# A change to a kernel

A Trainium2 kernel in Tile. Each change is traced through the code before it is run; then its result is given, and at the end why.

## The inputs

From the reference program:

~~~python
kernel_name = 'mk_pixart_seq_d1_seqx_r4_5fe24f'
~~~

The reference program's inputs, by name, type and shape:

~~~text
x: float32 [16, 256, 256]
cond_1024: float32 [16, 256]
ctx_1024: float32 [16, 256, 256]
L0_xcond_W_mod: float32 [256, 1536]
L0_xcond_b_mod: float32 [1536]
L0_xcond_W_qkv: float32 [256, 768]
L0_xcond_b_qkv: float32 [768]
L0_xcond_W_proj: float32 [256, 256]
L0_xcond_b_proj: float32 [256]
L0_xcond_W_qc: float32 [256, 256]
L0_xcond_b_qc: float32 [256]
L0_xcond_W_kvc: float32 [256, 512]
L0_xcond_b_kvc: float32 [512]
L0_xcond_W_cproj: float32 [256, 256]
L0_xcond_b_cproj: float32 [256]
L0_xcond_W_mlp1: float32 [256, 1024]
L0_xcond_b_mlp1: float32 [1024]
L0_xcond_W_mlp2: float32 [1024, 256]
L0_xcond_b_mlp2: float32 [256]
~~~

## The kernel

This version passes the check below. Parts that the changes do not touch are left out, as marked.

~~~python
from collections import defaultdict
from itertools import islice, zip_longest
from contextlib import ExitStack
import concourse.bass as bass
import concourse.tile as tile
from concourse import mybir
from concourse.masks import make_identity
from concourse._compat import with_exitstack
F32 = mybir.dt.float32
F32R = mybir.dt.float32r
AF = mybir.ActivationFunctionType
ALU = mybir.AluOpType
AX = mybir.AxisListType
P = 128
# ... lines 15 to 23 left out
):
    nc = tc.nc
    B, N, H = x.shape
# ... lines 27 to 29 left out
    NT = N // P
# ... lines 31 to 43 left out
    PE = InOrder(nc.tensor, True)
    ACT, DVE, POOL, SP = (InOrder(e, True) for e in (nc.scalar, nc.vector, nc.gpsimd, nc.sync))
    const = ctx.enter_context(tc.tile_pool(name="const", bufs=1))
    work = ctx.enter_context(tc.tile_pool(name="work", bufs=2))
    dram = ctx.enter_context(tc.tile_pool(name="dram", bufs=2, space=bass.MemoryType.DRAM))
    psum = ctx.enter_context(tc.tile_pool(name="psum", bufs=2, space=bass.MemoryType.PSUM))
    LONG, SHORT = "ga", "ring"
# ... lines 51 to 62 left out
    mxs = const.tile([P, 4, 80], F32, name="mxs")
    POOL.memset(mxs, 0.0)
    mxs = [mxs[:, i] for i in range(4)]
# ... lines 66 to 93 left out
    X = {}
    def tok(ap, b):
        return ap[b].rearrange("(t p) h -> p t h", p=P)
    def load_x(b):
        X[b] = work.tile([P, NT, H], F32, tag="x", name=f"x_{b}", bufs=6)
        SP.dma_start(X[b], tok(x, b))
    brow = const.tile([32, P], F32, name="brow")
    def stage(w_ap, c0, name, tag="pt", bufs=5, t=None, q=SP):
        if t is None:
# ... lines 103 to 109 left out
    def split(hi, lo, src, eng=POOL, hp=0):
        (DVE, POOL, ACT)[E_['HP'][hp]].tensor_copy(hi, src) if E_['HP'][hp] < 2 else ACT.copy(hi, src)
        eng.tensor_tensor(lo, src, hi, ALU.subtract)
# ... lines 113 to 128 left out
    gd = dram.tile([B, 4, H], F32, name="gd", bufs=1)
    cd = dram.tile([1, H], F32, name="cd", bufs=1)
    st = psum.tile([P, 2, 512], F32, tag="st", name="st", bufs=1)
    sp = [psum.tile([P, 512], F32, tag=f"s{i}", name=f"s{i}", bufs=1) for i in range(2)]
    spots = []
    def cols(dst, src, rhs, bias, name, stack=False, more=0.0):
        pst = st[:, len(spots) % 2, 2 * B * len(spots):]
        spots.append(name)
# ... lines 137 to 143 left out
        DVE.scalar_tensor_tensor(dst, pst[:, :n * B].rearrange("p (n b) -> p n b", b=B), more,
                                 bias.unsqueeze(2).to_broadcast([P, n, B]), ALU.add, ALU.add)
# ... lines 146 to 151 left out
    def f_load():
        X[0] = work.tile([P, NT, H], F32, tag="x", name="x_0", bufs=6)
        ACT.dma_start(X[0], tok(x, 0))
        for i, r in enumerate((BQKV, BQC)):
# ... lines 156 to 163 left out
    def f_silu():
        ACT.activation(dummy, mhalf, AF.Tanh)
        ACT.activation(th, c_sb, AF.Tanh, scale=0.5)
        DVE.scalar_tensor_tensor(th, th, 1.0, c_sb, ALU.add, ALU.mult)
# ... lines 168 to 173 left out
    def f_brow():
        pst = sp[1][:, :32]
# ... lines 176 to 190 left out
    def f_lo(i):
        w = (Wq, Wk, Wv)[i]
        if i < 2:
            POOL.tensor_tensor(chunks_of(w[1]), apart((wq, wk)[i]), chunks_of(w[0]), ALU.subtract)
        else:
            POOL.tensor_tensor(w[1], wv, w[0], ALU.subtract)
# ... lines 197 to 199 left out
    def f_mod(k):
# ... lines 201 to 205 left out
        DVE.tensor_tensor(cpT[:, 6 + k:8 + k], pst[:, :KC * B].rearrange("p (n b) -> p n b", b=B),
                          bT[:, BMOD + 6 + k:BMOD + 8 + k].unsqueeze(2).to_broadcast([P, KC, B]), ALU.add)
        if k:
            DVE.tensor_scalar(sc1[:, 1], cpT[:, 8:10], 1.0, None, ALU.add)
    def setup_rest():
        gb = work.tile([B, 2, 2, H], F32, tag="pt", name="gb", bufs=5)
        gA, bb = gb[:, 0], gb[:, 1]
# ... lines 213 to 224 left out
        POOL.tensor_tensor(gA[:, 0], gA[:, 0], bb[:, 0], ALU.add)
# ... lines 226 to 230 left out
        POOL.tensor_tensor(gA[:, 1], gA[:, 1], bb[:, 1], ALU.add)
        POOL.tensor_tensor(gA[:, 1], gA[:, 1], gA[:, 0], ALU.mult)
        SP.dma_start(gd[:, 0:2], gA)
# ... lines 234 to 240 left out
        POOL.tensor_tensor(bc, cs, bc, ALU.add)
# ... lines 242 to 246 left out
        split(Wp[0], Wp[1], wp)
        yield
        wqc, wvc = stage(W_qc, 0, "wqc_f", "c", 2), stage(W_kvc, H, "wvc_f", "x1", 6)
        split(chunks_of(Wkc[0]), chunks_of(Wkc[1]), apart(wkc))
        yield
        split(chunks_of(Wqc[0]), chunks_of(Wqc[1]), apart(wqc))
        yield
        split(Wvc[0], Wvc[1], wvc)
        yield
        split(Wcp[0], Wcp[1], wcp)
    class Box:
        pass
    def layernorm(src, name):
        o = Box()
        def stats():
            o.st = work.tile([P, NT, 6], F32, tag="bnst", bufs=4, name=f"st_{name}")
            for t in range(NT):
                DVE.bn_stats(o.st[:, t], src()[:, t])
        def rstd(power=True):
            o.mv = work.tile([P, NT, 2], F32, tag="bnmv", bufs=4, name=f"mv_{name}")
            for t in range(NT):
                DVE.bn_aggr(o.mv[:, t], o.st[:, t])
# ... lines 269 to 271 left out
        def pow():
            POOL.tensor_scalar(o.rs, o.mv[:, :, 1], EPS, None, ALU.add)
            POOL.tensor_tensor(o.rs, o.rs, mhalf, ALU.pow)
        def apply(eng=E_['LN'].get(name[0])):
            o.xn = work.tile([P, NT, H], F32, tag="xn", name=f"xn_{name}", bufs=3)
            for t in range(NT):
                if eng == "act":
                    ACT.activation(o.xn[:, t], src()[:, t], AF.Identity, bias=o.nb[:, t:t + 1],
                                   scale=o.rs[:, t:t + 1])
                elif eng == "dve":
                    DVE.tensor_scalar(o.xn[:, t], src()[:, t], o.mv[:, t, 0:1], o.rs[:, t:t + 1],
                                      ALU.subtract, ALU.mult)
                else:
                    if t == 0:
                        POOL.tensor_scalar(o.st[:, :, 0], o.mv[:, :, 0], -1.0, None, ALU.mult)
                    POOL.tensor_scalar(o.xn[:, t], src()[:, t], o.st[:, t, 0:1], o.rs[:, t:t + 1],
                                       ALU.add, ALU.mult)
        def apply_half(t, eng=POOL):
            if t == 0:
                o.xn = work.tile([P, NT, H], F32, tag="xn", name=f"xn_{name}", bufs=3)
                eng.tensor_scalar(o.xn[:, t], src()[:, t], o.mv[:, t, 0:1], o.rs[:, t:t + 1],
                                   ALU.subtract, ALU.mult)
            else:
                ACT.activation(o.xn[:, t], src()[:, t], AF.Identity, bias=o.nb[:, t:t + 1],
                               scale=o.rs[:, t:t + 1])
        def rstd_bias():
            rstd(False)
            o.nb = work.tile([P, NT], F32, tag="rstd", name=f"nb_{name}", bufs=4)
            DVE.tensor_scalar(o.nb, o.mv[:, :, 0], -1.0, None, ALU.mult)
# ... lines 301 to 303 left out
        def apply_bias():
            o.nb = work.tile([P, NT], F32, tag="rstd", name=f"nb_{name}", bufs=4)
            DVE.scalar_tensor_tensor(o.nb, o.mv[:, :, 0], -1.0, o.rs, ALU.mult, ALU.mult)
        o.apply_half, o.apply_bias = apply_half, apply_bias
        def stat(t):
            if t == 0:
                o.st = work.tile([P, NT, 6], F32, tag="bnst", bufs=4, name=f"st_{name}")
            DVE.bn_stats(o.st[:, t], src()[:, t])
        o.steps, o.pow, o.stat = [stats, rstd, apply], pow, stat
        return o
    def transposed(src, name, scale=None, pool=False):
        o = Box()
        def place(tag=SHORT):
            o.ps = ps_gen(f"psT_{name}", tag)
        def turn(fs=range(KC)):
            if len(fs) == KC:
                place()
            for f in fs:
                for t in range(NT):
                    PE.transpose(o.ps[:, f * N + t * P:f * N + (t + 1) * P],
                                 src()[:, t, f * P:(f + 1) * P], ident)
        def half(h, behind=None):
            rows = slice(64 * h, 64 * h + 64)
            for f in range(KC):
                for t in range(NT):
                    c = f * N + t * P + 64 * h
                    i = PE.transpose(o.ps[:, c:c + 64], src()[rows, t, f * P:(f + 1) * P], ident[rows, rows])
                    if behind is not None:
                        tc.add_manual_dep(i.ins, behind.ins.name, mybir.DependencyInfo(
                            mybir.DependencyClass.Sync, mybir.DependencyReason.DATA), reason="lanes of one bank")
                        behind = None
                    yield i
        o.half = half
        def high():
            hi = work.tile([P, KC, N], F32R, tag="xTh", name=f"xTh_{name}", bufs=4)
            lo = work.tile([P, KC, N], F32R, tag="xTl", name=f"xTl_{name}", bufs=4)
            o.xT = (hi, lo)
            if scale is None:
                ACT.copy(hi.rearrange("p k n -> p (k n)"), o.ps)
            else:
                for f in range(KC):
                    ACT.activation(hi[:, f], o.ps[:, f * N:(f + 1) * N], AF.Identity, scale=scale[f])
        def low():
            hi, lo = o.xT
            if scale is None:
                DVE.tensor_tensor(lo.rearrange("p k n -> p (k n)"), o.ps,
                                  hi.rearrange("p k n -> p (k n)"), ALU.subtract)
            else:
                for f in range(KC):
                    DVE.scalar_tensor_tensor(lo[:, f], o.ps[:, f * N:(f + 1) * N], scale[f],
                                             hi[:, f], ALU.mult, ALU.subtract)
        def full():
            o.y = work.tile([P, KC, N], F32, tag="y", name=f"y_{name}", bufs=1)
            if scale is None:
                ACT.copy(o.y.rearrange("p k n -> p (k n)"), o.ps)
            else:
                for f in range(KC):
                    ACT.activation(o.y[:, f], o.ps[:, f * N:(f + 1) * N], AF.Identity, scale=scale[f])
        def rest_pool():
            hi, lo = o.xT
            POOL.tensor_tensor(lo, o.y, hi, ALU.subtract)
        def low_pool():
            full()
            rest_pool()
        o.full, o.rest_pool, o.place = full, rest_pool, place
        o.parts = [turn, high, low]
        o.low_pool = low_pool
        o.turn, o.high, o.low = turn, high, low_pool if pool else low
# ... lines 372 to 386 left out
    def lane(o, half):
        rows = slice(half * 64, half * 64 + 64)
        for low in (False, True):
            for f in range(2):
                for k in range(KC):
                    for a, b in (((1, 0),) if low else ((0, 0), (0, 1))):
                        xT, W = o.src.xT, o.W
                        x_, w_ = xT[a][rows, k], W[b][rows, k]
                        if o.tok:
                            x_ = x_[:, f * P:(f + 1) * P]
                        else:
                            w_ = w_[:, f * P:(f + 1) * P]
                        i = PE.matmul(o.ps[:, f * N:(f + 1) * N], *((x_, w_) if o.tok else (w_, x_)),
                                      start=o.fresh, stop=(half == 1 and low and k == KC - 1),
                                      skip_group_check=True)
                        if half and o.behind:
                            tc.add_manual_dep(i.ins, o.behind.ins.name, mybir.DependencyInfo(
                                mybir.DependencyClass.Sync, mybir.DependencyReason.DATA), reason="lanes of one bank")
                            o.behind = None
                        o.fresh = False
                        yield i
    def begin_of(x, tag=None):
        x.ps, x.fresh, x.behind = ps_gen(f"ps_{x.name}", tag or (LONG if x.tok else SHORT)), True, None
    def side_by_side(x, y):
        return [lane(o, half) if o else iter(()) for half, o in enumerate((x, y))]
# ... lines 412 to 417 left out
    def run(steps, n=12):
        for _ in islice(steps, n):
            pass
    def to_stack(W, src, bias, dst, which, name):
# ... lines 422 to 424 left out
        def first():
            o.ps = ps_gen(f"ps_{name}", SHORT)
            mm3(o.ps[:, 0:N], W, 0, src.xT)
        def third():
            mm3(o.ps[:, N:], W, 1, src.xT)
        def second():
            third()
            high()
        def high():
            o.hi = work.tile([P, KC, N], F32R, tag="qkh", name=f"h_{name}", bufs=3)
            for f in range(KC):
                i = ACT.activation(o.hi[:, f], o.ps[:, f * N:(f + 1) * N], AF.Identity, bias=bias[f])
                if f == 0:
                    o.copied = i
        def low():
            if name == "k0":
                gap(work, 64, "gap_l")
            o.lo = work.tile([P, KC, N], F32R, tag="qkl", name=f"l_{name}", bufs=3)
            if name == "k0":
                gap(work, 192 + 128, "gap_mx")
            for f in range(KC):
                DVE.scalar_tensor_tensor(o.lo[:, f], o.ps[:, f * N:(f + 1) * N], bias[f], o.hi[:, f],
                                         ALU.add, ALU.subtract)
        def low_pool():
            o.lo = work.tile([P, KC, N], F32R, tag="qkl", name=f"l_{name}", bufs=3)
            y = work.tile([P, KC, N], F32, tag="y", name=f"y_{name}", bufs=1)
            for f in range(KC):
                ACT.activation(y[:, f], o.ps[:, f * N:(f + 1) * N], AF.Identity, bias=bias[f])
            POOL.tensor_tensor(o.lo, y, o.hi, ALU.subtract)
        def send(part, q=SP):
            row = (0, 3 - lo_row, lo_row)[part]
            q.dma_start(dst[row:row + 4 * 31 + 1:4].bitcast(F32), (o.hi if part < 2 else o.lo).bitcast(F32))
        def send_some(part, gs, q=SP):
            row, src = (0, 3 - lo_row, lo_row)[part], o.hi if part < 2 else o.lo
            for g in gs:
                q.dma_start(dst[row:row + 4 * 31 + 1:4, 2 * g:2 * g + 2].bitcast(F32),
                            src[g:g + 4 * 31 + 1:4].bitcast(F32))
# ... lines 462 to 471 stand in the diff
        o.parts = [first, second, low]
        o.third = third
        o.low_pool = low_pool
        o.high, o.low = high, low
        o.send_high = lambda: [send(part) for part in range(2)]
        o.send_low = lambda: send(2)
        o.steps = [first, second]
        return o
    def to_v(W, src, vt, name):
        o = Box()
        o.W, o.src, o.tok, o.name = W, src, True, f"v_{name}"
        def first():
            o.ps = ps_gen(f"psv_{name}", LONG)
            mm3_tok(o.ps[:, 0:H], src.xT, 0, W)
        def second():
            mm3_tok(o.ps[:, H:], src.xT, 1, W)
            keep()
        def keep():
            ACT.copy(vt[:, :, :, 0:2 * HD:2], o.ps.rearrange("p (t h i) -> p t h i", t=NT, h=NH))
        o.steps = [first, second]
        o.keep = keep
        return o
    X1 = {}
    G = {}
    X2d = dram.tile([B, N, H], F32, name="x2d", bufs=1)
    def load(u):
        if u.kind == "s":
            load_x(u.b)
        else:
            u.ct = work.tile([P, NT, H], F32, tag="c", name=f"c_{u.b}")
            SP.dma_start(u.ct, tok(ctxt, u.b))
    def bc_t(ap):
        return ap.unsqueeze(1).to_broadcast([P, NT, H])
    def build_pre(u):
        b = u.b
        if u.kind == "s":
            ln = layernorm(lambda: X[b], f"s{b}")
            u.ln = [ln]
            T = transposed(lambda: ln.xn, f"s{b}", [sc1[:, 0, f, b:b + 1] for f in range(KC)])
            u.T = [T]
            u.K = to_stack(Wk, T, [bqkv[:, 2 + f, b:b + 1] for f in range(KC)], u.k, 1, f"k{b}")
            u.Q = to_stack(Wq, T, [bqkv[:, f, b:b + 1] for f in range(KC)], u.q, 0, f"q{b}")
            u.V = to_v(Wv, T, u.v, f"s{b}")
        else:
# ... lines 516 to 520 left out
            u.T = [Tc, Tx]
            u.K = to_stack(Wkc, Tc, [bP[:, 1, 1, f:f + 1] for f in range(KC)], u.k, 1, f"kc{b}")
            u.Q = to_stack(Wqc, Tx, [bP[:, 1, 0, f:f + 1] for f in range(KC)], u.q, 0, f"qc{b}")
            u.V = to_v(Wvc, Tc, u.v, f"c{b}")
    def build_post(u):
        b, name = u.b, f"{u.kind}{u.b}"
        W = Wp if u.kind == "s" else Wcp
        o = Box()
        def begin():
            if u.kind == "c":
                return
            G[b] = work.tile([P, 2, H], F32, tag="g", name=f"g_{b}", bufs=3)
            SP.dma_start(G[b].rearrange("p a h -> p (a h)"),
                         gd[b, 0:2].rearrange("a h -> (a h)").partition_broadcast(P))
        def gate():
            if u.kind == "c":
                return
            o.xg = work.tile([P, NT, H], F32, tag="xg", name=f"xg_{b}")
            POOL.tensor_tensor(o.xg, X[b], bc_t(G[b][:, 1]), ALU.add)
# ... lines 540 to 550 left out
        def recip():
            DVE.reciprocal(o.S, o.S)
# ... lines 553 to 561 left out
        def high(eng=POOL):
            aT.xT = [work.tile([P, KC, N], F32R, tag=f"xT{c}", name=f"xT{c}_a{name}", bufs=4) for c in "hl"]
            eng.tensor_copy(aT.xT[0], o.U)
        def low(eng=POOL):
            eng.tensor_tensor(aT.xT[1], o.U, aT.xT[0], ALU.subtract)
        def proj(t, tag=SHORT):
            if t == 0:
                o.ps = ps_gen(f"psP_{name}", tag)
            mm3_tok(o.ps[:, t * H:(t + 1) * H], aT.xT, t, W)
        def end():
            t1 = work.tile([P, NT, H], F32, tag="t1", name=f"t1_{name}")
            o.t1 = t1
            ACT.copy(t1.rearrange("p t h -> p (t h)"), o.ps)
        def add():
            t1 = o.t1
            if u.kind == "s":
                POOL.tensor_tensor(t1, t1, bc_t(G[b][:, 0]), ALU.mult)
                X1[b] = work.tile([P, NT, H], F32, tag="x1", name=f"x1_{b}", bufs=6)
                POOL.tensor_tensor(X1[b], o.xg, t1, ALU.add)
            else:
                POOL.tensor_tensor(t1, t1, X1[b], ALU.add)
                o.out = t1
        def store():
            if u.kind == "c":
                SP.dma_start(tok(X2d, b), o.out)
        o.W, o.src, o.tok, o.name = W, aT, True, f"P_{name}"
        o.begin, o.gate, o.proj, o.end, o.add, o.store = begin, gate, proj, end, add, store
        o.pull, o.recip, o.spread, o.back, o.norm, o.high, o.low = pull, recip, spread, back, norm, high, low
        o.added = False
        u.post = o
    def heads(g):
        return [(par, 2 * g + j) for j in range(2) for par in range(2)]
    turn_of_s = [0]
    def s_tile(u, g, par, t, bank=None, home=sp):
        for j in range(2):
            yield PE.matmul((home[par] if home is sp else home[:, par])[:, j * N:(j + 1) * N],
                            u.q[par * 64:par * 64 + 63, 2 * g + j, t * P:(t + 1) * P],
                            u.k[par * 64:par * 64 + 63, 2 * g + j, :], start=True, stop=True)
    def maxima(u, e, par, home=sp):
        mx, a = place_of_max(u, e // 2)
        DVE.tensor_reduce(mx[:, par, a, e % 2], (home[par] if home is sp else home[:, par])
                          .rearrange("p (j n) -> p j n", j=2), AX.X, ALU.max)
    def place_of_max(u, g):
        four = lambda w: w[:, :16].rearrange("p (r a t) -> p r a t", r=2, a=4)
        if u.n == 0 and g < 4:
            return four(mxs[2 + g // 2]), slice(2 * (g % 2), 2 * (g % 2) + 2)
        if g in (1, 2):
            return four(mxs[u.n % 2]), slice(2 * g - 2, 2 * g)
        w = mxs[2 + (u.n - (g == 0)) % 2][:, :16].rearrange("p (i r a t) -> p i r a t", i=2, r=2, a=2)
        return w[:, int(g == 0)], slice(0, 2)
    def m_part(u, hf):
        pst = ps_gen(f"psm_{u.n}_{hf}", SHORT)[:16, :P]
        PE.transpose(pst, mxs[2 + hf][:, :16], ident)
# ... lines 615 to 618 left out
    def m_row(pst, *parts, late=False):
        m = work.tile([16, P], F32R, tag="m", name="m", bufs=1)
        ACT.mul(m[:pst.shape[0]], pst, -1.0)
        row, sends = 0, []
        for u, pair, n in parts:
            sends.append(lambda u=u, pair=pair, n=n, row=row: SP.dma_start(
# ... lines 625 to 629 left out
    def t_part(u, pair, par):
        for c in range(NT):
            PE.matmul(st[:, par, c * N:(c + 1) * N],
                      u.k[par * 64:par * 64 + 64, pair, c * P:(c + 1) * P],
                      u.q[par * 64:par * 64 + 64, pair, :], start=True, stop=True)
# ... lines 635 to 651 left out
    def bank_of(u, g):
        banks[u.n, g] = ps_gen(f"o_{u.n}_{g}", "gb" if g else "ga")
    def begin_o(u, g):
        if u.at_g != g:
# ... lines 656 to 658 left out
            u.po = banks[u.n, g].rearrange("p (g n) -> p g n", g=2)
    def av_part(u, g):
        if g % 2 == 0:
            begin_o(u, g)
        for c in range(NT):
            for h in range(4):
                par, pair = h // 2, 2 * g + h % 2
                PE.matmul(u.po[h * 32:(h + 1) * 32, g % 2], u.v[:, c, par * 8 + pair], u.pt[pair][:, par, c],
                          start=(c == 0), stop=(c == NT - 1), tile_position=(0, h * 32))
    def o_out(u, half):
        if True:
            if half == 0:
                u.oT = work.tile([P, 2, 2, N], F32, tag="oT", name=f"oT_{u.n}", bufs=1)
            ACT.copy(u.oT[:, half].rearrange("p g n -> p (g n)"), u.po.rearrange("p g n -> p (g n)"))
    AHEAD = 5
    seq = [("s", b) for b in range(AHEAD)]
    for b in range(B):
        if b + AHEAD < B:
            seq.append(("s", b + AHEAD))
        seq.append(("c", b))
    units = []
    for n, (kind, b) in enumerate(seq):
        u = Box()
        u.n, u.kind, u.b = n, kind, b
# ... lines 683 to 686 left out
        units.append(u)
    nu = len(units)
    M = {}
    order = [0] + list(range(2, B)) + [1]
    def mlp_load(b):
        m = M[b] = Box()
# ... lines 693 to 696 left out
    def mlp_bias(b):
        POOL.tensor_tensor(M[b].xt, M[b].xt, bc_t(cb), ALU.add)
    def mlp_stats(b):
        M[b].ln.steps[0]()
        M[b].ln.steps[1]()
    def mlp_apply(b):
        M[b].ln.steps[2]("pool" if b < 2 else "dve")
    def mlp_residual(b):
        m = M[b]
        m.g = work.tile([P, 2, H], F32, tag="g", name=f"gm_{b}", bufs=3)
        SP.dma_start(m.g.rearrange("p a h -> p (a h)"),
                     gd[b, 2:4].rearrange("a h -> (a h)").partition_broadcast(P))
        m.xg = work.tile([P, NT, H], F32, tag="xg", name=f"xmg_{b}")
        DVE.tensor_tensor(m.xg, m.xt, bc_t(m.g[:, 1]), ALU.add)
    def mlp_T(b):
        m = M[b]
        pst = m.ps = ps_gen(f"psT_m{b}", SHORT if b < 3 else LONG)
# ... lines 714 to 717 left out
    def mlp_xT(b, f):
        m = M[b]
# ... lines 720 to 722 left out
        y, (hi, lo), src = m.y, m.xT, m.ps[:, f * N:(f + 1) * N]
        DVE.tensor_scalar(y[:, f], src, sc1[:, 1, f, b:b + 1], cpT[:, 6 + f, b:b + 1], ALU.mult, ALU.add)
        if b not in E_['DV']:
            ACT.activation(hi[:, f], src, AF.Identity, bias=cpT[:, 6 + f, b:b + 1], scale=sc1[:, 1, f, b:b + 1])
        elif f == KC - 1:
            DVE.tensor_copy(hi, y)
        if f == KC - 1:
            (DVE if b else POOL).tensor_tensor(lo, y, hi, ALU.subtract)
# ... lines 731 to 737 left out
    def mlp_first(b, c, park=None):
        ph = ps_gen(f"ph_{b}_{c}", SHORT).rearrange("p (j n) -> p j n", j=2)
        for j in range(2):
            mm3(ph[:, j], W1, 2 * c + j, M[b].xT)
        if park is not None:
# ... lines 743 to 746 left out
            for j in range(2):
                f = BM1 + 2 * c + j
                if b or c == NCH - 1:
                    DVE.tensor_scalar(kept[:, j], ph[:, j], bT[:, f:f + 1], None, ALU.add)
                else:
                    ACT.activation(kept[:, j], ph[:, j], AF.Identity, bias=bT[:, f:f + 1])
            ph = kept
        M[b].h[c] = ph
    def mlp_ahead(b, c):
        ph = M[b].h.pop(c)
# ... lines 757 to 761 left out
        POOL.tensor_tensor(hl, hf, hh, ALU.subtract)
        M[b].hT[c] = (hh, hl)
        yield
    def mlp_gelu(b, c):
        if c in M[b].hT:
            return
        ph = M[b].h.pop(c)
# ... lines 769 to 771 left out
        for dst in (hf, hh):
# ... lines 773 to 775 left out
            for j in range(2):
                f = BM1 + 2 * c + j
                ACT.activation(dst[:, j], ph[:, j], AF.Gelu_apprx_tanh, bias=bT[:, f:f + 1])
        POOL.tensor_tensor(hl, hf, hh, ALU.subtract)
        M[b].hT[c] = (hh, hl)
    def mlp_second(b, c):
        m = M[b]
        hT = m.hT.pop(c)
        if c == 0:
            m.po = [(st[:, t, :H] if order.index(b) % 2 else sp[t][:, :H]) for t in range(NT)]
        for t in range(NT):
            mm3_tok(m.po[t], hT, t, [W2[0][:, 2 * c:2 * c + 2], W2[1][:, 2 * c:2 * c + 2]],
# ... lines 788 to 790 left out
        elif c == NCH - 1:
            t1 = work.tile([P, NT, H], F32, tag="t1", name=f"mt_{b}")
            for t in range(NT):
                DVE.tensor_tensor(t1[:, t], m.po[t], m.g[:, 0], ALU.mult)
            y = work.tile([P, NT, H], F32, tag="x1", name=f"y_{b}", bufs=6)
            DVE.tensor_tensor(y, m.xg, t1, ALU.add)
            SP.dma_start(tok(out, b), y)
    def mlp_last(b):
        m = M[b]
        t1 = work.tile([P, NT, H], F32, tag="t1", name=f"mt_{b}")
        y = work.tile([P, NT, H], F32, tag="x1", name=f"y_{b}", bufs=6)
        for t in range(NT):
            DVE.tensor_tensor(t1[:, t], m.po[t], m.g[:, 0], ALU.mult)
            DVE.tensor_tensor(y[:, t], m.xg[:, t], t1[:, t], ALU.add)
# ... lines 805 to 808 left out
    def mlp_w1():
        wf = []
        SP.dma_start(cb, cd[0].partition_broadcast(P))
        for j in range(4):
            wf.append(stage(W_mlp1, j * H, f"w1_{j}", "x", 6))
            yield
        for j in range(4):
            c = slice(j * H, (j + 1) * H)
            split(W1[0][:, :, c], W1[1][:, :, c], wf[j], hp=1)
            yield
    def mlp_w2():
# ... lines 820 to 825 left out
        for j in range(4):
            wf.append(work.tile([P, 2, H], F32, tag="x", name=f"w2_{j}", bufs=6))
# ... lines 828 to 833 left out
        DVE.tensor_tensor(gB[:, 0], pst[:B, :H], bb[:, 0], ALU.add)
        POOL.tensor_tensor(gB[:, 1], bb[:, 1], gB[:, 0], ALU.mult)
        SP.dma_start(gd[:, 2:4], gB)
        for j, t in enumerate(wf):
            yield
            split(W2[0][:, 2 * j:2 * j + 2], W2[1][:, 2 * j:2 * j + 2], t, hp=2)
# ... lines 840 to 842 left out
    at = defaultdict(list)
    w1, w2, rest = mlp_w1(), mlp_w2(), setup_rest()
    u0, u1 = units[:2]
    def one_rows(i, q=SP):
        for par in range(2):
            q.dma_start(qks[i][1][par * 64 + 63:par * 64 + 64].bitcast(F32), ones)
    u2 = units[2]
    word = {}
    for n, v in (("0", u0), ("1", u1), ("2", u2)):
        for c in "KQV":
            o = getattr(v, c)
            for k, f in zip("abc", o.steps):
                word[c + n + k] = f
        for k, f in zip("abc", v.ln[0].steps):
            word["L" + n + k] = f
        word["L" + n + "n"] = v.ln[0].rstd_bias
        word["L" + n + "f"] = lambda v=v: (v.ln[0].apply_bias(), v.ln[0].apply_half(0, DVE), v.ln[0].apply_half(1))
        word["L" + n + "e"] = lambda v=v: v.ln[0].steps[2]("act")
        word["T" + n + "a"] = lambda v=v: (v.T[0].turn(), v.T[0].high())
        word["T" + n + "b"] = v.T[0].low
    for n, v in (("0", u0), ("1", u1), ("2", u2)):
        word["T" + n + "t"], word["T" + n + "h"], word["T" + n + "l"] = v.T[0].parts
        word["T" + n + "p"] = v.T[0].low_pool
        for c in "KQ":
            o = getattr(v, c)
            word[c + n + "l"] = o.parts[2]
            word[c + n + "m"], word[c + n + "h"] = o.third, o.high
            word[c + n + "p"] = o.low_pool
            for q, k in enumerate("xys"):
# ... lines 872 to 876 left out
    for n in range(2):
        for i in range(16):
            word[f"s{n}.{i}"] = lambda n=n, i=i: in_turn(s_tile(units[n], i // 4, i // 2 % 2, i % 2))
# ... lines 880 to 884 left out
    for n in range(3):
        for h, c in enumerate("qk"):
            for e, q in (("", DVE), ("p", POOL)):
# ... lines 888 to 891 left out
    for n in range(40):
        word[f"b{n}"] = lambda n=n: busy(n, sp[0])
        word[f"d{n}"] = lambda n=n: busy(n, ps_gen("ps_warm", SHORT))
        word[f"c{n}"] = lambda n=n: busy(n, st[:, 1])
    for n in (2, 3, 4):
        word[f"ld{n}"] = lambda n=n: load(units[n])
    u3 = units[3]
    for k, f in zip("abpc", (u3.ln[0].steps[0], lambda: u3.ln[0].steps[1](False), u3.ln[0].pow, u3.ln[0].steps[2])):
        word["L3" + k] = f
    word["ldm"], word["cpm0"], word["cpm2"] = f_mod_load, lambda: f_mod(0), lambda: f_mod(2)
    word["M0"] = lambda: m_part(u0, 0)
    word["rest"] = lambda: next(rest, None)
    word["vone"] = lambda: [POOL.memset(v[:, :, :, 1:2 * HD:2], 1.0) for v in vts]
    for n, f in (("load", f_load), ("silu", f_silu), ("turn", f_turn), ("brow", f_brow),
                 ("scale", f_scale), ("shift", f_shift)):
        word[n] = f
    for i in range(3):
        for n, f in (("b", f_b), ("hi", f_hi), ("lo", f_lo)):
            word[n + "qkv"[i]] = lambda f=f, i=i: f(i)
    for w in E_['PRE'].split():
        word[w]()
    for p, ws in E_['SL'].items():
        at[p] += [word[w] for w in ws.split()]
    ACT.on, POOL.on, SP.on = E_['ON']
    at_end = defaultdict(list)
    def end(p, f, *a):
        at_end[p // 16 - 1, p % 16].append(lambda: f(*a))
    for b, ps in enumerate(E_['M']):
        for p, f in zip(ps, (mlp_load, mlp_bias, mlp_stats, mlp_apply, mlp_T, mlp_x0, mlp_x1)):
            end(p, f, b)
    for c, p in enumerate(E_['E']):
        end(p, mlp_first, 0, c, ((2, 0), (2, 1), ("x1", 6), (0, 0))[c])
    for c, p in enumerate(E_['H']):
        end(p, mlp_first, 1, c, (("c", 2), ("x1", 6))[c // 2])
    def unit(n):
        return units[n] if 0 <= n < nu else None
    held = {}
    def after(a, b):
# ... lines 930 to 939 stand in the diff
        return [(cost, x.step)] * n
    def do(f, *a):
        return [(0.0, lambda: f(*a))]
    def weave(*sides):
        at_, sides = [0.0, 0.0], [list(s) for s in sides]
        while any(sides):
            i = min((i for i in range(2) if sides[i]), key=lambda i: at_[i])
            cost, f = sides[i].pop(0)
            f()
            at_[i] += cost
    def mark(x, key):
        held[key] = SP.nop()
        after(held[key], x.last)
    def mark_half(x, o):
        if o:
            mark(x, "half")
            o.behind = held["half"]
    def maxima_of(v, e, par):
        if v:
            maxima(v, e, par)
    def staged(v, e):
        s = scores(v, e)
        return [some(s[par], 2) + do(maxima_of, v, e, par) for par in range(2)]
    def spare(n, gate=True):
        p1, _, p3 = (v and v.post for v in map(unit, (n - 1, n - 2, n - 3)))
        if p3 and not p3.added:
            p3.add()
        if p1 and gate:
            p1.gate()
# ... lines 969 to 975 stand in the diff
    def turns(bank, w):
        def one():
            m = m_half(w, bank, 1)
            held["M"] = SP.nop()
            after(held["M"], m)
# ... lines 981 to 986 stand in the diff
            in_turn(*[s_tile(v, k // 2, par, k % 2, par, home) for par in range(2)])
            if home is sp:
                for par in range(2):
                    maxima(v, k, par)
            else:
                mx, a = place_of_max(v, k // 2)
                DVE.tensor_reduce(mx[:, :, a, k % 2], st.rearrange("p r (j n) -> p r j n", j=2), AX.X, ALU.max)
            return
        cur, prev, nxt = unit(n), unit(n - 1), unit(n + 1)
        q2, q3, q4 = (v if v and v.n >= m else None
                      for v, m in zip(map(unit, (n + 2, n + 3, n + 4)), (1, 2, 3)))
        p1, p2, p3 = (v and v.post for v in map(unit, (n - 1, n - 2, n - 3)))
        alone = n > nu - 3
        lc = q4 if q4 and q4.kind == "c" else None
        ls = q4 if q4 and q4.kind == "s" else None
        lx = q3 if q3 and q3.kind == "c" else None
        late = lc and lc.b in (0, B - 1)
        shared = 6 < n < nu - 4
        first = n == 0
        PV = None if alone else q2 and q2.V if first else p2
        T0, T1 = q3 and q3.T[0], lx and lx.T[1]
        t = [Lane(t_part(cur, k, par)) for par in range(2)]
        if k in (1, 2, 3):
            s = staged(nxt, k + 1)
        elif k in (5, 6):
            s = staged(nxt, k + 1)
        elif k == 7:
            s = staged(q2, 0)
        if k == 0:
            if first:
                a, b = scores(nxt, 0)
                weave(some(a, 2), some(b, 2))
                maxima(nxt, 0, 1)
                maxima(nxt, 0, 0)
            if "m" in held:
                m_row(*held.pop("m"))
# ... lines 1023 to 1028 stand in the diff
                av_part(prev, 2)
                av_part(prev, 3)
# ... lines 1031 to 1039 stand in the diff
            if nxt:
                a, b = scores(nxt, 1)
                weave(some(a, 2), some(b, 2))
                maxima(nxt, 1, 1)
                maxima(nxt, 1, 0)
# ... lines 1045 to 1069 stand in the diff
                p1.pull_values(1)
            v = unit(n + 5)
            if v and n:
                load(v)
            if n > 6:
                cur.post.begin()
            if 3 < n < nu - 3:
                unit(n - 4).post.store()
            if q2:
                q2.K.send_low()
            if lc:
                lc.ln[0].stat(0)
            if lx:
                if lx.b in (0, B - 1):
                    lx.ln[1].steps[0]()
                lx.ln[1].steps[1]()
                lx.ln[1].steps[2]()
# ... lines 1087 to 1106 stand in the diff
                ls.ln[0].steps[0]()
            if not (q3 and q3.kind == "c"):
                spare(n)
# ... lines 1110 to 1129 stand in the diff
            if parts:
                held["m"] = (cur.po[:8 * len(parts), 1, :P], *parts)
            if prev:
                p1.recip()
                p1.spread()
        elif k == 4:
            if "m" in held:
# ... lines 1137 to 1142 stand in the diff
            weave(some(t[0], 2), some(t[1], 2))
            exp(cur, 4)
# ... lines 1145 to 1160 stand in the diff
                maxima(nxt, 5, 1)
                maxima(nxt, 5, 0)
            if q3 and q3.kind == "c":
                spare(n, not lc)
# ... lines 1165 to 1180 stand in the diff
                if l_:
                    l_.ln[0].steps[1]()
                    l_.ln[0].steps[2]()
            if prev:
                p1.back()
# ... lines 1186 to 1200 stand in the diff
                cur.post.begin()
                cur.post.pull(0)
            if not nxt:
                av_part(cur, 2)
            if p3 and not nxt:
                p3.store()
            if lx and lc:
                p1.gate()
                if not late:
                    lc.ln[1].steps[0]()
# ... lines 1211 to 1224 stand in the diff
                    p3.store()
            if late:
                p2.add()
                p2.added = True
            elif lc and not lx:
                lc.ln[1].steps[0]()
            if n == 0:
                load(unit(5))
            if n == nu - 1:
                p2.add()
                p2.store()
    for n in range(-1, nu):
        ACT.on = E_['ON'][0] or n >= nu - 1
        if n == nu - 3:
            ring[:] = "gc", "gd"
        for k in range(8):
            beat(n, k)
            for f in at[n, k]:
                f()
            if (n - nu, k) in W1P:
                next(w1, None)
            if (n - nu, k) in W2P:
                next(w2, None)
            for q in (2 * k, 2 * k + 1):
                for f in at_end[n - nu, q]:
                    f()
    last = units[-1]
    ring.append("gb")
    ACT.activation(dummy, mhalf, AF.Gelu_apprx_tanh)
    av_part(last, 3)
    o_out(last, 1)
    o, o1 = last.post, units[-2].post
    pst = iter([lambda: o.pull(1), lambda: [f(DVE) for f in (o1.norm, o1.high, o1.low)],
                lambda: (o.recip(), o.spread()), lambda: o1.proj(0, SHORT), lambda: o1.proj(1),
                lambda: (o1.end(), o1.add(), o1.store(), o.back()), lambda: None,
                o.norm, o.high, o.low, lambda: None,
                lambda: o.proj(0, SHORT), lambda: o.proj(1), lambda: (o.end(), o.add(), o.store())])
# ... lines 1262 to 1269 left out
    for i, (b, c) in enumerate(chunks):
        ACT.on = i < E_['AP']
# ... lines 1272 to 1314 left out
def kernel(**inputs):
# ... lines 1316 to 1322 left out
    for name, a in _layout(inputs).items():
        arrays[f"in_{name}_dram"] = a
        args.append(nc.dram_tensor(f"in_{name}_dram", a.shape, _mybir.dt.from_np(a.dtype), kind="ExternalInput").ap())
    for i, (shape, dtype) in enumerate(_OUTS):
        dt = _mybir.dt.from_np(_np.dtype(dtype))
        args.append(nc.dram_tensor(f"out_{i}_dram", shape, dt, kind="ExternalOutput").ap())
# ... lines 1329 to 1332 left out
~~~

## The check

Each version is built for the chip and then run in the instruction-level simulator with its race detector on. The run must end, and the outputs must be finite and agree with the reference within bounds. A version can fail by a data race, a semaphore race, a deadlock, NaN or inf, wrong values, a read of memory that it has not written, or a refusal by the build. The simulator fills memory that was never written with NaN and refuses most reads of bytes that still belong to an earlier tile. Tile gives a tile its slot at its first write; tiles of one tag take their slots in the order in which the code first writes them, while other ready work may be reordered; a deadlock over slots is found when the kernel is built.

## Change 1, to the kernel above

~~~diff
--- before.py
+++ after.py
@@ -462,10 +462,10 @@
         o.send, o.send_some = send, send_some
         def low_shared():
             o.lo = work.tile([P, KC, N], F32R, tag="qkl", name=f"l_{name}", bufs=3)
-            DVE.scalar_tensor_tensor(o.lo[:, 0], o.ps[:, 0:N], bias[0], o.hi[:, 0], ALU.add, ALU.subtract)
             y = work.tile([P, KC, N], F32, tag="y", name=f"y_{name}", bufs=1)[:, 1]
             ACT.activation(y, o.ps[:, N:], AF.Identity, bias=bias[1])
             o.y = y
+            DVE.scalar_tensor_tensor(o.lo[:, 0], o.ps[:, 0:N], bias[0], o.hi[:, 0], ALU.add, ALU.subtract)
         def low_rest():
             POOL.tensor_tensor(o.lo[:, 1], o.y, o.hi[:, 1], ALU.subtract)
         o.low_shared, o.low_rest = low_shared, low_rest
@@ -930,10 +930,10 @@
         tc.add_manual_dep(a.ins, b.ins.name, mybir.DependencyInfo(
             mybir.DependencyClass.Sync, mybir.DependencyReason.DATA), reason="lanes of one bank")
     def scores(v, e):
-        return [Lane(s_tile(v, e // 2, par, e % 2, par, sp) if v else iter(())) for par in range(2)]
+        return [Lane(s_tile(v, e // 2, par, e % 2, par, sp) if v else None) for par in range(2)]
     class Lane:
         def __init__(self, steps):
-            self.steps, self.last = steps, None
+            self.steps, self.last = steps or iter(()), None
         def step(self):
             self.last = next(self.steps, self.last)
     def some(x, n=1, cost=1.0):
@@ -969,7 +969,7 @@
     def half_of(x, half, tag=None):
         if x and tag:
             begin_of(x, tag)
-        return Lane(lane(x, half) if x else iter(()))
+        return Lane(lane(x, half) if x else None)
     def turned(T, h):
         x = Lane(T.half(h, held["T"] if h else None))
         return some(x, 4, 0.55) + ([] if h else do(mark, x, "T"))
@@ -981,6 +981,30 @@
         def zero():
             after(m_half(w, bank, 0), held["M"])
         return [(0.55, zero)], [(0.55, one)]
+    PLAN = {
+        1: (("X2 T X6", "X7 s X3"), ("X9", "X7 s X2")),
+        2: (("r X4 k Y3 s", "X2 T s Y4"), ("r X3 k Y5 s", "X3 s Y3")),
+        3: (("Y9 M s", "Y4 M Y2 s Y2"), ("Y7 M s", "Y4 M Y2 s Y3")),
+    }
+    def lay(k, plain, t, m, parts, o):
+        sides = []
+        for h, words in enumerate(PLAN[k % 4][plain]):
+            side = []
+            for w in words.split():
+                c, c_n = w[0], int(w[1:] or 0)
+                if c in "XY":
+                    side += some(held[c][h], c_n)
+                elif c == "T":
+                    side += turned(t, h)
+                elif c == "k":
+                    side += do(mark_half, held["X"][0], o)
+                elif c == "M":
+                    side += m[h] if m else []
+                else:
+                    side += held["s"][h] if c == "r" else parts[h]
+            sides.append(side)
+        held["s"] = parts
+        weave(*sides)
     def beat(n, k):
         if n < 0:
             v, home = unit(n + 1), (st, sp)[k % 2]
@@ -1023,6 +1047,10 @@
             if q2:
                 q2.K.high()
                 q2.K.send_high()
+                if q2.kind == "c":
+                    q2.T[1].high()
+                elif shared:
+                    q2.K.low_shared()
             weave(some(t[0], 2), some(t[1], 2))
             exp(cur, 0)
             if prev:
@@ -1031,9 +1059,7 @@
             if first:
                 m_part(cur, 1)
             if q2:
-                if shared:
-                    q2.K.low_shared()
-                else:
+                if not shared or q2.kind == "c":
                     q2.K.low()
                 if q2.kind == "c":
                     q2.T[1].parts[2]()
@@ -1045,25 +1071,19 @@
             if p2:
                 p2.norm()
                 p2.high()
+            if q2 and shared and q2.kind == "s":
+                q2.K.low_rest()
+            if p2:
                 p2.low()
-            if q2 and shared:
-                q2.K.low_rest()
         elif k == 1:
             weave(some(t[0], 2), some(t[1], 2))
             exp(cur, 1)
+            held["X"] = [half_of(q2 and q2.Q, 0, "gc"), half_of(None if first else q2 and q2.V, 1)]
             if q2:
-                X = held["X"] = half_of(q2.Q, 0, "gc")
-                Y = held["Y"] = half_of(None if first else q2.V, 1)
-                if not first:
-                    q2.V.behind = q2.K.copied
-                if T0:
-                    T0.place("gd")
-                    weave(some(X, 2) + turned(T0, 0) + some(X, 6) + s[0],
-                          some(Y, 7) + s[1] + some(Y, 3))
-                else:
-                    weave(some(X, 8) + s[0], some(Y, 6) + s[1] + some(Y, 2))
-            else:
-                weave(s[0], s[1])
+                q2.V.behind = None if first else q2.K.copied
+            if T0:
+                T0.place("gd")
+            lay(k, not T0, T0, None, s, None)
             if prev:
                 o_out(prev, 1)
                 p1.pull_sums(1)
@@ -1087,20 +1107,10 @@
         elif k == 2:
             weave(some(t[0], 2), some(t[1], 2))
             exp(cur, 2)
-            if q2:
-                X, Y = held["X"], held["Y"]
-                X2 = held["X2"] = half_of(PV, 0, "gb")
-                Y2 = held["Y2"] = half_of(q2.Q, 1)
-                q0 = some(X, 4) + do(mark_half, X, q2.Q)
-                if T0:
-                    weave(q0 + some(X2, 4) + s[0],
-                          some(Y, 2) + turned(T0, 1) + s[1] + some(Y2, 4))
-                else:
-                    weave(q0 + some(X2, 4) + s[0], some(Y, 4) + s[1] + some(Y2, 4))
-                if not first:
-                    q2.V.keep()
-            else:
-                weave(s[0], s[1])
+            held["Y"] = [half_of(PV, 0, "gb"), half_of(q2 and q2.Q, 1)]
+            lay(k, not T0, T0, None, s, q2 and q2.Q)
+            if q2 and not first:
+                q2.V.keep()
             if lc:
                 lc.ln[0].stat(1)
             if ls:
@@ -1110,20 +1120,12 @@
         elif k == 3:
             weave(some(t[0], 2), some(t[1], 2))
             exp(cur, 3)
-            if q3:
-                q3.T[0].high()
-                if q3.kind == "c" and n < nu - 4:
-                    q3.T[0].full()
             parts = [(cur, 6, 2)] * (n > 0) + [(nxt, 0, 2)] * bool(nxt)
             w = mxs[2 + n % 2][:, 8 * (n == 0):]
             bank_of(cur, 0)
             begin_o(cur, 0)
-            M0, M1 = turns(cur.po[:, 1, :P], w) if parts else ([], [])
-            if q2:
-                X2, Y2 = held["X2"], held["Y2"]
-                weave(some(X2, 8) + s[0] + M0, some(Y2, 6) + M1 + s[1] + some(Y2, 2))
-            else:
-                weave(s[0] + M0, M1 + s[1])
+            m = turns(cur.po[:, 1, :P], w) if parts else None
+            lay(k, not T0, None, m, s, None)
             if alone and p2:
                 p2.proj(0)
                 p2.proj(1)
@@ -1137,6 +1139,9 @@
                 m_row(*held.pop("m"))
             if alone and p2:
                 p2.end()
+            if q3:
+                q3.T[0].high()
+                q3.T[0].parts[2]()
             if q2:
                 q2.Q.high()
                 q2.Q.send_high()
@@ -1145,16 +1150,8 @@
             av_part(cur, 0)
             av_part(cur, 1)
             if q2:
-                if shared and q3.kind == "s":
-                    q2.Q.low_shared()
-                    q2.Q.low_rest()
-                else:
-                    q2.Q.low()
+                q2.Q.low()
                 q2.Q.send_low()
-            if q3 and q3.kind == "c" and n < nu - 4:
-                q3.T[0].rest_pool()
-            elif q3:
-                q3.T[0].parts[2]()
             if nxt:
                 a, b = scores(nxt, 5)
                 weave(some(a, 2), some(b, 2))
@@ -1165,16 +1162,12 @@
         elif k == 5:
             weave(some(t[0], 2), some(t[1], 2))
             exp(cur, 5)
-            X = held["X"] = half_of(q3 and q3.K, 0, "gc" if q3 else None)
-            if PV and PV.ps is not None:
+            held["X"] = [half_of(q3 and q3.K, 0, "gc"), half_of(PV, 1)]
+            if PV:
                 PV.behind = q2.Q.copied
-            Y = held["Y"] = half_of(PV, 1)
             if T1:
                 T1.place("gd")
-                weave(some(X, 2) + turned(T1, 0) + some(X, 6) + s[0],
-                      some(Y, 7) + s[1] + some(Y, 3))
-            else:
-                weave(some(X, 8) + s[0], some(Y, 6) + s[1] + some(Y, 2))
+            lay(k, not T1, T1, None, s, None)
             o_out(cur, 0)
             cur.post.pull(0) if n >= 7 else None
             for l_ in (lc, ls):
@@ -1186,15 +1179,8 @@
         elif k == 6:
             weave(some(t[0], 2), some(t[1], 2))
             exp(cur, 6)
-            X, Y = held["X"], held["Y"]
-            X2 = held["X2"] = half_of(q3 and q3.V, 0, "ga" if q3 else None)
-            Y2 = held["Y2"] = half_of(q3 and q3.K, 1)
-            k0 = some(X, 4) + do(mark_half, X, q3 and q3.K)
-            if T1:
-                weave(k0 + some(X2, 4) + s[0],
-                      some(Y, 2) + turned(T1, 1) + s[1] + some(Y2, 4))
-            else:
-                weave(k0 + some(X2, 4) + s[0], some(Y, 4) + s[1] + some(Y2, 4))
+            held["Y"] = [half_of(q3 and q3.V, 0, "ga"), half_of(q3 and q3.K, 1)]
+            lay(k, not T1, T1, None, s, q3 and q3.K)
             if PV:
                 q2.V.keep() if first else p2.end()
             if n < 7:
@@ -1211,14 +1197,11 @@
         elif k == 7:
             weave(some(t[0], 2), some(t[1], 2))
             exp(cur, 7)
-            if T1:
-                T1.high()
             if nxt:
                 bank_of(cur, 2)
                 begin_o(cur, 2)
-            X2, Y2 = held["X2"], held["Y2"]
-            M0, M1 = turns(cur.po[:, 1, :P], mxs[nxt.n % 2]) if nxt else ([], [])
-            weave(some(X2, 8) + s[0] + M0, some(Y2, 6) + M1 + s[1] + some(Y2, 2))
+            m = turns(cur.po[:, 1, :P], mxs[nxt.n % 2]) if nxt else None
+            lay(k, not T1, None, m, s, None)
             if nxt:
                 held["m"] = (cur.po[:16, 1, :P], (nxt, 2, 4))
                 if p3 and n > nu - 5:
~~~

### Trace

1. The diff in order:
- `low_shared`: the ACT copy into `y` (tag "y", bufs=1) comes before the DVE write of `o.lo[:, 0]`.
- `scores`, `half_of`: a missing unit gives `Lane(None)`, and `Lane` substitutes `iter(())`.
- `PLAN` and `lay`: tables of weave order, and a new `held["s"]`.
- k=0: `q2.T[1].high()` or `low_shared` early; `low_rest` between `p2.high` and `p2.low`.
- k=1, 2, 3 and 5, 6, 7: hand weaves replaced by `lay`; banks gc, gd, gb, ga, `sp`.
- k=3, 4: `T[0].high` and its low part both at k=4; `full`/`rest_pool` and the shared Q path dropped.
- k=5: `PV.behind` set without the `ps` test. k=7: `T1.high` moved to the next k=0.

2. Does each lane issue all its matmuls? `lane` yields 2·2·2=8 high and 2·2·1=4 low, so 12 with KC=2.
- T row: X side 0 is 2+6+4=12, X side 1 is 7+3+2=12, Y side 0 is 3+9=12, Y side 1 is 4+4+2+2=12.
- Plain row: 9+3, 7+2+3, 5+7, 3+4+2+3; each is 12.
- A half transpose has KC·NT=4 steps, and `some(x, 4, 0.55)` takes them all.

The stops all arrive: X is complete in the k=2 or k=6 lay, before `V.keep()` or `p2.end()`. Y is complete at k=3 or k=7, before `Q.high` (k=4) and `K.high` (k=0).

3. `PLAN[1]` side 0 has no `s`. Is half 0 of the scores lost? `held["s"] = parts` keeps it, and k=2 starts side 0 with `r`, read before `held["s"]` is overwritten. So e=2 par 0 is issued at k=2, then e=3 par 0 at the end of k=2, and e=4 at k=3. k=5 to 6 does the same for e=6 and 7. Each maximum follows its tile and precedes the next write of `sp[0]`, so k=4's `scores(nxt, 5)` finds bank 0 read.

4. Does `M` read maxima too early? At k=3 it reads `mxs[2 + n % 2]`: pairs 6,7 of cur (e=6,7, finished in the previous unit's k=6) and pairs 0,1 of nxt (e=0 from k=7, e=1 from k=0). The `s` now behind `M` is e=4, written to `mxs[nxt.n % 2]`. At k=7 `M` reads e=2 to 5 of nxt, all done by k=4; the `s` there is q2's e=0, in `mxs[2 + (n+1) % 2]`. No read moves ahead of its write.

5. Does `zero` run before `one` sets `held["M"]`? Side 1 reaches `M` at cost 4, side 0 at 9 (T row) or 7 (plain). `one` is first, and its nop carries the completion to `zero`.

6. The sharp risk: row tiles 0 and 1 of one bank must not overlap; the Trainium skill's PSUM page says two TensorE writes from different row tiles of one tiling mode into one bank and quadrant at the same time collide. Is `o.behind` set before Q's half 1 starts at k=2?
- T row: side 0 is r (0,1), X4 (2 to 5), `k` at 6. Side 1 is X2 →2, T →4.2, s →6.2, first Y at 6.2. `k` comes first.
- Plain row: side 0 is r, X3 at 2, 3, 4, `k` at 5. Side 1 is X3, s at 3 and 4, the maximum at 5, first Y at 5. This ties; `min` over `range(2)` takes side 0, so `k` runs first.

Empty lanes keep their costs, so the times hold at the edges. At a middle unit k=6 has the same arithmetic for K. The nop waits on `X[0].last`, the 12th half-0 matmul in both rows.

7. V's half 1 waits on `K.copied`. Is V's half 0 complete by then? At k=7 in the T row V's last half-0 step is at 8, while K's last two half-1 steps are at 8.55 and 9.55. In the plain row it is 6 against 8.55 to 10.55. The copy reads K's bank after K's last write by the bank-level dependency, and matmuls complete in program order, as the Trainium skill's TensorE page states. The same figures hold at k=3 for PV against Q, with `Q.copied` created at k=4 before k=5 uses it. `PV.behind` without the `ps` test: n=1 has no p2 and an `alone` unit takes none, so PV is None; n=0 and the other n≥2 began PV at k=2 with "gb".

8. T halves: half 0 at k=1 ends with `mark(x, "T")`; `turned(t, 1)` fetches `held["T"]` when k=2 is laid, after that. k=5 and 6 match for T1. Each T is fully turned before its high part.

9. Banks. `ga`: cur.po from k=3, copied by `o_out(cur, 0)` at k=5, V from k=6, kept at k=2. `gb`: prev copied at k=1, PV from k=2, ended at k=6, cur again at k=7. `gd`: T0 is read at k=4 before T1's first write at k=5; T1 is read at k=0 before T0's at k=1. For a c unit the old `full` let gd go at k=3; whether a left-out slot word takes gd just after that beat cannot be seen. For s units the old low part was already at k=4.

10. Slots of xTh and xTl, bufs=4, also used by `aT`. The order remains T1, aT, T0. T1 at n+1 k=0 reuses aT(n-1), last read at n-1 k=6. aT(n+1) reuses T0(n-1), last read by Q at n k=3. T0(n+1) reuses aT(n), and aT(n+2) reuses T0(n), whose V reads end at n+1 k=2. Each release precedes its new write, so no cycle forms.

11. k=0 branches. `shared` with kind s: `low_shared`, no `low`, then `low_rest`. Kind c or not shared: `low` only. `K.lo` is always written before `send_low` at k=1. `o.y` is written by ACT before POOL reads it, from SBUF as POOL requires. For c, T[1].high (k=0) precedes its low part, which uses `o.xT`; both precede Q's lane at k=1. In `low_shared` the ACT and DVE reads of one K bank are on disjoint columns, and Tile orders a same-bank pair.

12. Ends. n=nu-3: q3 is None, so Y and T words are empty lanes, and `q2.T[1].high()` still serves the last c unit. n=nu-1: `held["X"]` lanes are empty, `mark_half` gets None and skips, and `m` is None at k=7. At n=0, X side 1 is empty at k=1 and V runs as PV under gb, `begin_of` clearing `behind`.

13. The forecast is a pass. The riskiest new access is Q's or K's half 1 entering a bank still being written by half 0, where the plain row ties at cost 5. `i = min((i for i in range(2) if sides[i]), key=lambda i: at_[i])` closes it by taking side 0. The remaining doubt is the left-out slot words that could ask for gd between k=3 and k=4.

Verdict before the run: it passes the check (chance of passing: 84 in 100).

### Result

The version passed the check.

## Why change 1 passed

A near version failed with a data race:

~~~text
PsumBankConflict: PSUM bank conflict (core 0): PE WRITE(ps_q2_577) and the earlier PE WRITE(ps_q2_577) both use PSUM bank 5, partitions 0-31, and nothing orders them: the earlier instruction is PE instruction #225 and engine PE is only synchronized with PE instructions through #204. PSUM collision: two Tensor Engine matmuls from different row tiles (stationary operands at SBUF partitions 0 and 64, tiling mode 64x128) write the same PSUM bank quadrant (partitions 0-127 and 0-127) without ordering. The PE array runs different row tiles of one tiling mode concurrently; on trn2 this is NRT error 1004 (PSUM_COLLISION) at 4 or more fp32 columns per matmul and silently wrong sums at 1-2 columns.
[cut]
~~~

From that version to this one:

~~~diff
--- before.py
+++ after.py
@@ -935,9 +935,8 @@
         def __init__(self, steps):
             self.steps, self.last = steps or iter(()), None
-            self.there = steps is not None
         def step(self):
             self.last = next(self.steps, self.last)
     def some(x, n=1, cost=1.0):
-        return [(cost, x.step)] * n if x.there else []
+        return [(cost, x.step)] * n
     def do(f, *a):
         return [(0.0, lambda: f(*a))]
~~~

The place most likely to break is Q's two halves in one PSUM bank. Half 0 and half 1 are different row tiles. The rule, from the message and the Trainium skill's PSUM page, is that they may not overlap in a bank quadrant. `mark_half` must therefore run before half 1's first matmul, and the costs in `weave`, with `min` taking side 0 at a tie, decide that.

At n=0, k=2, the T row applies. Side 0 is `r X4 k ...`, so `k` runs at cost 6. Side 1 is `X2 T s Y4`, and its `X` lane is empty because `None if first` made it so. In this version `return [(cost, x.step)] * n` still charges that lane 2. Side 1 reaches `Y` at 2 + 2.2 + 2 = 6.2, after `k`, so `o.behind` is set and the first half-1 matmul gets its Sync edge.

The near version returned `[]` for an absent lane. Side 1 then reached `Y` at 4.2, before `k` at 6. Half 1 began with `behind` None while half 0 was still being issued. The message shows this on `ps_q2_577`, partitions 0 and 64, "nothing orders them". Unit 2's Q is first laid at n=0; the name fits that, and PE #225 is likely a half-0 matmul. The plain row ties at 5, and `min` takes side 0.

On a chip. No chip run of this version is shown, and a pass in the simulator leaves that open.

The trace in hindsight. The forecast was right. Step 6 decided it: the costs 6 and 6.2, with "Empty lanes keep their costs", which is exactly what the near version lacked. Step 13 credits the tie-break for the plain row; the near run shows that the charge for an empty lane matters too.

Step 12 is false: "q3 is None, so Y and T words are empty lanes" at n=nu-3. At k=2 both Y lanes are real there, since `alone` is false and both `PV` and `q2` exist; only k=6 and k=7 have two empty Y lanes. The plain rows then used hold no T word.

Step 9's doubt rested on left-out slot words; the pass settles it for this build and simulator run.

To carry over. When issue order comes from a cost-based weave and a marker must precede another row tile's matmuls in the same bank, recompute both sides' costs for the units whose lanes are absent, and check whether an absent lane still adds its cost.
